# Reordering the overlap of the last attention units with the first WKV rows across the scalar, vector and pool engines

A Trainium2 kernel in raw Bass, reviewed for correctness before it was run.

## The reference

~~~python
import numpy as np
import jax
import jax.numpy as jnp
def _softmax(x, axis=-1):
    return jax.nn.softmax(x, axis=axis)
def _gelu(x):
    return jax.nn.gelu(x, approximate=True)
def _silu(x):
    return jax.nn.silu(x)
def _sigmoid(x):
    return jax.nn.sigmoid(x)
def _layernorm(x, axis=-1, eps=1e-05):
    m = jnp.mean(x, axis=axis, keepdims=True)
    v = jnp.var(x, axis=axis, keepdims=True)
    return (x - m) / jnp.sqrt(v + eps)
def _scatter_add(tgt, idx, src, axis=0):
    return tgt.at[idx].add(src)
def _segment_sum(src, seg, n):
    return jax.ops.segment_sum(src, seg, n)
kernel_name = 'mk_decoder_postln_d1_seqx_r4_c3e902'
def setup_inputs(seed: int=0):
    np.random.seed(seed)
    _w = jnp.asarray
    def _rec_inputs():
        import jax
        import jax.numpy as jnp
        _rk = jax.random.key(seed)
        x = 0.000341 + 1 * jax.random.normal(jax.random.fold_in(_rk, 1), (8, 256, 512), jnp.float32)
        _lenS = 256 - jax.random.randint(jax.random.fold_in(_rk, 7), (8,), 0, max(1, 256 // 4) + 1, jnp.int32)
        _lenS2 = 256 - jax.random.randint(jax.random.fold_in(_rk, 8), (8,), 0, max(1, 256 // 4) + 1, jnp.int32)
        _ctx_2048P = jax.random.normal(jax.random.fold_in(_rk, 11), (8, 16, 512), jnp.float32)
        _ctx_2048c = jax.random.dirichlet(jax.random.fold_in(_rk, 511), 0.3 * jnp.ones((16,), jnp.float32), (8, 256))
        _ctx_2048t = jnp.einsum('bsk,bkd->bsd', _ctx_2048c, _ctx_2048P)
        _ctx_2048t = _ctx_2048t * jax.lax.rsqrt(jnp.mean(jnp.square(_ctx_2048t)) + 1e-12) * 0.953939
        ctx_2048 = -1.47943e-05 + 1.00017 * (_ctx_2048t + 0.3 * jax.random.normal(jax.random.fold_in(_rk, 611), (8, 256, 512), jnp.float32))
        return (x, ctx_2048)
    x, ctx_2048 = _rec_inputs()
    def _L0_attn_setup():
        import jax, jax.numpy as jnp
        import numpy as np
        BLOCK = 64
        key = jax.random.key(seed)
        ks = jax.random.split(key, 6)
        b, n, hid = (2, 1024, 512)
        h, d = (16, 128)
        x = jax.random.normal(ks[0], (b, n, hid), dtype=jnp.float32)
        slope_rate = jax.random.uniform(ks[1], (h, 1, 1), dtype=jnp.float32)
        Wqkv = jax.random.normal(ks[2], (3 * h * d, hid), dtype=jnp.float32) * 0.02
        Wg = jax.random.normal(ks[3], (h * d, hid), dtype=jnp.float32) * 0.02
        norm_w = jnp.ones((h * d,), dtype=jnp.float32)
        Wo = jax.random.normal(ks[4], (hid, h * d), dtype=jnp.float32) * 0.02
        return {'x': x, 'slope_rate': slope_rate, 'Wqkv': Wqkv, 'Wg': Wg, 'norm_w': norm_w, 'Wo': Wo}
    _L0_attn_all = _L0_attn_setup()
    _L0_attn_in = {k: v for k, v in _L0_attn_all.items() if k in ('slope_rate', 'Wqkv', 'Wg', 'norm_w', 'Wo')}
    del _L0_attn_all
    def _L0_xattn_setup():
        import jax, jax.numpy as jnp
        import numpy as np
        def _wkv(time_decay, time_first, k, v):
            w = -jnp.exp(time_decay)
            u = time_first
            B, T, C = k.shape
            aa = jnp.zeros((B, C), dtype=k.dtype)
            bb = jnp.zeros((B, C), dtype=k.dtype)
            pp = jnp.full((B, C), -1e+38, dtype=k.dtype)
            def step(carry, kv_t):
                aa, bb, pp = carry
                kt, vt = kv_t
                ww = u + kt
                q = jnp.maximum(pp, ww)
                e1 = jnp.exp(pp - q)
                e2 = jnp.exp(ww - q)
                y_t = (e1 * aa + e2 * vt) / (e1 * bb + e2)
                ww2 = pp + w
                q2 = jnp.maximum(ww2, kt)
                e1b = jnp.exp(ww2 - q2)
                e2b = jnp.exp(kt - q2)
                new_carry = (e1b * aa + e2b * vt, e1b * bb + e2b, q2)
                return (new_carry, y_t)
            ks = jnp.transpose(k, (1, 0, 2))
            vs = jnp.transpose(v, (1, 0, 2))
            _, ys = jax.lax.scan(step, (aa, bb, pp), (ks, vs))
            return jnp.transpose(ys, (1, 0, 2))
        key = jax.random.key(seed)
        k1, k2, k3, k4 = jax.random.split(key, 4)
        B, T, C = (8, 256, 512)
        return {'batch_size': B, 'seq_len': T, 'embedding_dim': C, 'time_decay': jax.random.normal(k1, (C,), dtype=jnp.float32), 'time_first': jax.random.normal(k2, (C,), dtype=jnp.float32), 'k': jax.random.normal(k3, (B, T, C), dtype=jnp.float32), 'v': jax.random.normal(k4, (B, T, C), dtype=jnp.float32)}
    _L0_xattn_all = _L0_xattn_setup()
    _L0_xattn_in = {k: v for k, v in _L0_xattn_all.items() if k in ('time_decay', 'time_first')}
    del _L0_xattn_all
    def _L0_ffn_setup():
        import jax, jax.numpy as jnp
        import numpy as np
        EPS = 1e-06
        Q_B = 128.0
        def layer_norm(x):
            mean = jnp.mean(x, axis=-1, keepdims=True)
            var = jnp.var(x, axis=-1, keepdims=True)
            return (x - mean) / jnp.sqrt(var + EPS)
        def absmax_quant(x):
            gamma = jnp.max(jnp.abs(x), axis=-1, keepdims=True)
            x_hat = jnp.clip(x * Q_B / gamma, -Q_B + EPS, Q_B - EPS)
            return x_hat * gamma / Q_B
        def ternarize_weights(w):
            gamma = jnp.mean(jnp.abs(w))
            return jnp.sign(jnp.round(w / (gamma + EPS))) * gamma
        def bitlinear(x, w):
            xn = layer_norm(x)
            x_hat = xn + jax.lax.stop_gradient(absmax_quant(xn) - xn)
            w_hat = w + jax.lax.stop_gradient(ternarize_weights(w) - w)
            return jnp.einsum('bsd,od->bso', x_hat, w_hat)
        key = jax.random.key(seed)
        k1, k2, k3 = jax.random.split(key, 3)
        B, S, D = (4, 512, 512)
        x = jax.random.normal(k1, (B, S, D), dtype=jnp.float32)
        w_fc = jax.random.normal(k2, (4 * D, D), dtype=jnp.float32) / np.sqrt(D)
        w_proj = jax.random.normal(k3, (D, 4 * D), dtype=jnp.float32) / np.sqrt(4 * D)
        return {'x': x, 'w_fc': w_fc, 'w_proj': w_proj}
    _L0_ffn_all = _L0_ffn_setup()
    _L0_ffn_in = {k: v for k, v in _L0_ffn_all.items() if k in ('w_fc', 'w_proj')}
    del _L0_ffn_all
    return {'x': x, 'ctx_2048': ctx_2048, 'L0_attn_slope_rate': _L0_attn_in['slope_rate'], 'L0_attn_Wqkv': _L0_attn_in['Wqkv'], 'L0_attn_Wg': _L0_attn_in['Wg'], 'L0_attn_norm_w': _L0_attn_in['norm_w'], 'L0_attn_Wo': _L0_attn_in['Wo'], 'L0_xattn_time_decay': _L0_xattn_in['time_decay'], 'L0_xattn_time_first': _L0_xattn_in['time_first'], 'L0_ffn_w_fc': _L0_ffn_in['w_fc'], 'L0_ffn_w_proj': _L0_ffn_in['w_proj']}
def reference(x, ctx_2048, L0_attn_slope_rate, L0_attn_Wqkv, L0_attn_Wg, L0_attn_norm_w, L0_attn_Wo, L0_xattn_time_decay, L0_xattn_time_first, L0_ffn_w_fc, L0_ffn_w_proj):
    import jax
    import jax.numpy as jnp
    def _L0_attn_ref(x, slope_rate, Wqkv, Wg, norm_w, Wo):
        import jax, jax.numpy as jnp
        import numpy as np
        BLOCK = 64
        b, n, hid = x.shape
        h = slope_rate.shape[0]
        d = Wqkv.shape[0] // (3 * h)
        nb = n // BLOCK
        qkv = jax.nn.silu(x @ Wqkv.T).reshape(b, n, h, 3 * d)
        q, k, v = jnp.split(qkv, 3, axis=-1)
        q = q.transpose(0, 2, 1, 3)
        k = k.transpose(0, 2, 1, 3)
        v = v.transpose(0, 2, 1, 3)
        s = slope_rate.astype(jnp.float32)
        arr = jnp.arange(1, BLOCK + 1, dtype=jnp.float32)
        q_decay = jnp.exp(-s * arr[:, None])
        k_decay = jnp.exp(-s * (BLOCK - arr[:, None]))
        idx = arr[:, None] - arr[None, :]
        diag_decay = jnp.where(idx >= 0, jnp.exp(-s * idx), 0.0)
        block_decay = jnp.exp(-s * BLOCK)
        def chunk(t):
            return t.reshape(b, h, nb, BLOCK, d).transpose(2, 0, 1, 3, 4)
        qc, kc, vc = (chunk(q), chunk(k), chunk(v))
        def step(kv, qkv_blk):
            qi, ki, vi = qkv_blk
            out_nd = jnp.einsum('bhmd,bhde->bhme', qi * q_decay, kv)
            qk = jnp.einsum('bhmd,bhnd->bhmn', qi, ki) * diag_decay
            out_d = jnp.einsum('bhmn,bhne->bhme', qk, vi)
            kv_new = block_decay * kv + jnp.einsum('bhmd,bhme->bhde', ki * k_decay, vi)
            return (kv_new, out_nd + out_d)
        kv0 = jnp.zeros((b, h, d, d), dtype=jnp.float32)
        _, out_blocks = jax.lax.scan(step, kv0, (qc, kc, vc))
        out = out_blocks.transpose(1, 2, 0, 3, 4).reshape(b, h, n, d)
        out = out.transpose(0, 2, 1, 3).reshape(b, n, h * d)
        eps = jnp.finfo(jnp.float32).eps
        rms = jax.lax.rsqrt(jnp.mean(out * out, axis=-1, keepdims=True) + eps)
        out = out * rms * norm_w
        gate = jax.nn.sigmoid(x @ Wg.T)
        return gate * out @ Wo.T
    def _L0_xattn_ref(batch_size, seq_len, embedding_dim, time_decay, time_first, k, v):
        import jax, jax.numpy as jnp
        import numpy as np
        def _wkv(time_decay, time_first, k, v):
            w = -jnp.exp(time_decay)
            u = time_first
            B, T, C = k.shape
            aa = jnp.zeros((B, C), dtype=k.dtype)
            bb = jnp.zeros((B, C), dtype=k.dtype)
            pp = jnp.full((B, C), -1e+38, dtype=k.dtype)
            def step(carry, kv_t):
                aa, bb, pp = carry
                kt, vt = kv_t
                ww = u + kt
                q = jnp.maximum(pp, ww)
                e1 = jnp.exp(pp - q)
                e2 = jnp.exp(ww - q)
                y_t = (e1 * aa + e2 * vt) / (e1 * bb + e2)
                ww2 = pp + w
                q2 = jnp.maximum(ww2, kt)
                e1b = jnp.exp(ww2 - q2)
                e2b = jnp.exp(kt - q2)
                new_carry = (e1b * aa + e2b * vt, e1b * bb + e2b, q2)
                return (new_carry, y_t)
            ks = jnp.transpose(k, (1, 0, 2))
            vs = jnp.transpose(v, (1, 0, 2))
            _, ys = jax.lax.scan(step, (aa, bb, pp), (ks, vs))
            return jnp.transpose(ys, (1, 0, 2))
        assert seq_len <= 256
        return _wkv(time_decay, time_first, k, v)
    def _L0_ffn_ref(x, w_fc, w_proj):
        import jax, jax.numpy as jnp
        import numpy as np
        EPS = 1e-06
        Q_B = 128.0
        def layer_norm(x):
            mean = jnp.mean(x, axis=-1, keepdims=True)
            var = jnp.var(x, axis=-1, keepdims=True)
            return (x - mean) / jnp.sqrt(var + EPS)
        def absmax_quant(x):
            gamma = jnp.max(jnp.abs(x), axis=-1, keepdims=True)
            x_hat = jnp.clip(x * Q_B / gamma, -Q_B + EPS, Q_B - EPS)
            return x_hat * gamma / Q_B
        def ternarize_weights(w):
            gamma = jnp.mean(jnp.abs(w))
            return jnp.sign(jnp.round(w / (gamma + EPS))) * gamma
        def bitlinear(x, w):
            xn = layer_norm(x)
            x_hat = xn + jax.lax.stop_gradient(absmax_quant(xn) - xn)
            w_hat = w + jax.lax.stop_gradient(ternarize_weights(w) - w)
            return jnp.einsum('bsd,od->bso', x_hat, w_hat)
        h = bitlinear(x, w_fc)
        h = jax.nn.gelu(h, approximate=False)
        return bitlinear(h, w_proj)
    x = _layernorm(x + _L0_attn_ref(x, L0_attn_slope_rate, L0_attn_Wqkv, L0_attn_Wg, L0_attn_norm_w, L0_attn_Wo), axis=-1)
    x = _layernorm(x + _L0_xattn_ref(8, 256, 512, L0_xattn_time_decay, L0_xattn_time_first, x, ctx_2048), axis=-1)
    x = _layernorm(x + _L0_ffn_ref(x, L0_ffn_w_fc, L0_ffn_w_proj), axis=-1)
    return x
_drawn_inputs = setup_inputs
def setup_inputs(seed=0):
    import zlib
    import numpy as np
    out = dict(_drawn_inputs(seed))
    spreads = {'L0_attn_norm_w': (1.0, 0.2)}
    factors = {}
    for name, (base, spread) in spreads.items():
        noise = np.random.default_rng([zlib.crc32(name.encode()), seed]).standard_normal(out[name].shape)
        drawn = base * np.exp(spread * noise) if base else spread * noise
        out[name] = jnp.asarray(drawn.astype(out[name].dtype))
    for name, factor in factors.items():
        out[name] = (out[name] * factor).astype(out[name].dtype)
    return out
~~~

## The kernel before

This version passed the check below.

Parts that the change does not touch are left out, as marked.

~~~python
from contextlib import ExitStack
import concourse.bass as bass
from concourse import mybir
P = 128
F32 = mybir.dt.float32
F32R = mybir.dt.float32r
F16 = mybir.dt.float16
ALU = mybir.AluOpType
ACT = mybir.ActivationFunctionType
AX_X = mybir.AxisListType.X
BATCH, SEQ, HID = 8, 256, 512
TOKENS = BATCH * SEQ
HEADS, DH = 16, 128
INNER = 2048
KT = HID // P
FT = INNER // P
GT = 512
GROUPS = TOKENS // GT
TILES = TOKENS // P
BT = SEQ // P
PROJ = 3
PAIRS = HEADS // 2
PER_PAIR = 2 * GROUPS
UNITS = PAIRS * PER_PAIR
CHUNKS = 16
CW = KT * INNER * 2 // CHUNKS
LN_EPS = 1e-5
FFN_EPS = 1e-6
RMS_EPS = 1.1920928955078125e-07
X_SCALE = 64.0
SPLIT_TOP = 32768.0
TINY = 1e-30
H_SCALE = 8.0
ABS_PAIRS = (1, 3)
TERN_PAIRS = (3, 7)
TERN_UNITS = (2, 6)
def decoder_layer(nc, x_t, x_rows, ctx_t, w_heads, slopes, norm_w, decay, first, w_ffn, out):
    with ExitStack() as ctx:
        def sem(name):
            return ctx.enter_context(nc.semaphore(name))
        def sb(name, shape, dt=F32, stack=ctx):
            return stack.enter_context(nc.sbuf_tensor(name, shape, dt))
        bank = [ctx.enter_context(nc.psum_tensor(f"bank{i}", [P, 512], F32)) for i in range(8)]
# ... lines 44 to 81 left out
        NORMS = NX, NR, NH, NO = range(4)
# ... lines 83 to 204 left out
        PJ = bank[0:2]
        SC = bank[2:4]
        OT, VB = bank[4], bank[5]
        YB = bank[6:8]
        Q, K, G = range(PROJ)
        V = PROJ
        XB = SC[1][:, 400:400 + KT]
        WB = SC[1][:, 408:408 + PROJ + 1]
        TR = bank[0:2]
        FC = bank[2:4]
        HT = bank[4:6]
        PR = bank[6:8]
# ... lines 217 to 227 left out
        def _(sp):
# ... lines 229 to 248 left out
            load_w(1)
            for dst, src in ((normw, norm_w), (dec, decay), (fst, first)):
                sp.dma_start(dst[:, :], src).then_inc(small_in, 16)
            sp.wait_ge(wv_split, 1)
# ... lines 253 to 313 left out
        def _(pe):
# ... lines 315 to 545 left out
            def row(b, s, first=False, next_row=True, second_row=True):
                U = UNITS
                for f in range(4):
                    fc(b, 0, f)
                    if first and f == 1:
                        mix(U - 1, PER_PAIR - 1)
                    if first and f >= 2:
                        output(U - 1, PAIRS - 1, 1, 2 * f - 4)
                        output(U - 1, PAIRS - 1, 1, 2 * f - 3)
                if first:
                    pe.wait_ge(sq_added, UNITS)
                    pe.wait_ge(col_ok, 1)
                    square_totals(2, GROUPS)
                    pe.wait_ge(evacuated, PROJ * UNITS)
                if second_row:
                    turn_x1(b + 2, TR, BT * b + BT)
                for f in range(4):
                    fc(b, 1, f)
                    if first and f == 0:
                        pe.wait_ge(gate_done, UNITS)
                        pe.wait_ge(squared, UNITS)
                    if first and f == 1:
                        pe.wait_ge(rms_in_ok, 3)
                    turn_h(b, 0, f)
                if first:
                    pe.wait_ge(y_added, 4 * UNITS)
                proj(b, 0, 0, 2)
                if next_row:
                    turn_back(b + 1, b + 3 if second_row else b + 2, TR)
                turn_h(b, 1, 0)
                turn_h(b, 1, 1)
# ... lines 577 to 599 left out
            for tt in range(4):
                output(UNITS - 2, PAIRS - 1, 0, tt)
            row(0, 0, first=True)
            with pe.Fori(0, (BATCH - 4) // 2) as i:
                row(2 * i + 1, 1)
                row(2 * i + 2, 0)
            row(BATCH - 3, 1)
            row(BATCH - 2, 0, second_row=False)
            row(BATCH - 1, 1, next_row=False, second_row=False)
        @block.scalar
        def _(act):
# ... lines 611 to 652 left out
                fn(k_hi[:, :, :], first_keys(k_t), ACT.Copy).then_inc(k_hi_ok, 1)
            def split_probs(u):
                for b in range(2):
                    act.wait_ge(masked_off, 2 * u + b + 1)
                    fn(p_hi[:, b, :], probs[:, b, 0:SEQ], ACT.Copy).then_inc(p_hi_ok, 1)
            def copy_v(u, t):
                g, i = t // 2, t % 2
                wait(act, mixed, u)
                act.wait_ge(v_evac, u - i + 2)
                fn(v_hi[:, :, :], v_all[:, g % 2, :, i, :].rearrange("p (b j) d -> p b j d", b=2)[:, :, 0, :],
                   ACT.Copy).then_inc(v_hi_ok, 1)
            def copy_key(b, s, turned):
                act.wait_ge(x1_turned, b + 1)
                wait(act, r_ok, 2 * b - 2)
                for c in range(2):
                    fn(key[:, s, 2 * c:2 * c + 2, :], turned[c][:, :].rearrange("p (a b) -> p a b", a=2),
                       ACT.Copy).then_inc(key_ok, 1)
            def exps1(b, s):
                act.wait_ge(key_ok, 2 * b + 2)
                wait(act, scans_ok, 2 * KT * b)
                for c in range(KT):
                    fn(ek1[:, c, :], key[:, s, c, :], ACT.Exp,
                       bias=u_neg[:, c:c + 1]).then_inc(ek1_ok, 1)
            def exps2(b, s):
                wait(act, num_ok, b)
                for c in range(KT):
                    fn(ek2[:, c, :], key[:, s, c, :], ACT.Exp,
                       bias=u_min[:, c:c + 1]).then_inc(ek2_ok, 1)
            def exp_ln_tables():
                nc.scalar.preload_act_table_set('natural_log_exp_and_others')
            def invert(b):
                act.wait_ge(den_ok, b + 1)
                wait(act, y_ok, 2 * b)
                fn(rec[:, :, :], den[:, :, :], ACT.Ln).then_inc(ln_ok, 1)
                act.wait_ge(ln_ok, b + 1)
                fn(rec[:, :, :], rec[:, :, :], ACT.Exp, scale=-1.0).then_inc(inv_ok, 1)
            def unit(p, t, first_pair=False, last_pair=False):
                u = PER_PAIR * p + t
                g, i = t // 2, t % 2
                first_unit = first_pair and t == 0
                lag1 = not first_unit
                evacuate(u, t, Q, first_unit)
                split_q(u)
                if lag1:
                    split_probs(u - 1)
                if first_pair and t in (1, 2, 4):
                    for kt in range(KT):
                        split_x(t // 2 + 1, kt)
                evacuate(u, t, K, first_unit)
                split_k(u)
                if last_pair and t in (4, 5):
                    copy_key(t - 4, t - 4, SC)
                if last_pair and t == 7:
                    second_norm(0, 0, SC)
                if lag1:
                    square(u - 1)
                evacuate(u, t, G, first_unit)
                if first_unit:
                    evacuate_v(1, 1, 0, 0, 0, VB)
                    evacuate_v(2, 1, 0, 0, 1, YB[0])
                elif first_pair and t == 1:
                    evacuate_v(3, 2, 0, 1, 0, VB)
                    evacuate_v(4, 2, 0, 1, 1, YB[0])
                elif not (last_pair and t >= 6):
                    if t < 6:
                        scaled = g + 2 if first_pair else GROUPS + p
                    else:
                        scaled = GROUPS + p + 1
                    evacuate_v(u + 3, scaled, u, (g + 1) % GROUPS, i, VB)
                copy_v(u, t)
                if t < 2 and not first_pair:
                    decay(2 * p + t, t, 2 * (u - 1))
                if first_pair and t == 2:
                    act.wait_ge(small_in, 16 * 3)
                    fn(exp_dec[:, :], dec[:, :], ACT.Exp).then_inc(dec_exp, 1)
                    act.wait_ge(dec_exp, 1)
                    fn(ew[:, :], exp_dec[:, :], ACT.Exp, scale=-1.0).then_inc(ew_ok, 1)
                if last_pair and t == 4:
                    act.wait_ge(bias_ok, 2)
                    exps1(0, 0)
                    exps2(0, 0)
                if last_pair and t == 5:
                    exp_ln_tables()
                    invert(0)
                if last_pair and t == 6:
                    exps1(1, 1)
                    exps2(1, 1)
                if last_pair and t == 7:
                    split_x2(0)
                    input_norm(2)
                    exp_ln_tables()
                    invert(1)
            def pair(p, first_pair=False, last_pair=False):
                for t in range(PER_PAIR):
                    unit(p, t, first_pair, last_pair)
            def split_x2(b):
                for t in range(BT):
                    act.wait_ge(xq_turned, BT * b + t + 1)
                    fn(xq_hi[:, t, :, :], FC[t][:, :].rearrange("p (a b) -> p a b", a=KT), ACT.Copy,
                       scale=X_SCALE).then_inc(xqh_ok, 1)
            def gelu(b, t, f):
                n = BT * b + t
                if f == 0:
                    wait(act, hq_turned, 4 * (n - 1))
                act.wait_ge(fc_done, 4 * n + f + 1)
                fn(hid[:, t, f * 512:(f + 1) * 512], FC[f % 2][:, :], ACT.Gelu, scale=sc_fc[:, t:t + 1],
                   accum_out=hsum[:, t, f:f + 1]).then_inc(gelu_ok, 1)
            def mean(b, t):
                n = BT * b + t
                act.wait_ge(gelu_ok, 4 * n + 4)
                wait(act, pr_read, n - 1)
                fn(hsum_dump[:, :], hsum[:, t, :], ACT.Identity, scale=-1.0 / INNER,
                   accum_out=nmean[:, t:t + 1]).then_inc(mean_ok, 1)
            def variance(b, t):
                n = BT * b + t
                act.wait_ge(mean_ok, n + 1)
                fn(hid_sq[:, :], hid[:, t, :], ACT.Square, bias=nmean[:, t:t + 1],
                   accum_out=hssq[:, t:t + 1]).then_inc(hsq_ok, 1)
            def result_norm(b):
                act.wait_ge(shift_ok[NO], b + 1)
                for t in range(BT):
                    fn(y_out[:, t, :], y_out[:, t, :], ACT.Identity, scale=rstd[:, NO, t:t + 1],
                       bias=nshift[:, NO, t:t + 1]).then_inc(out_ok, 1)
            def second_norm(b, s, turned):
                act.wait_ge(shift_ok[NR], b + 1)
                for t in range(BT):
                    fn(x2[:, s, t, :], turned[t][:, :], ACT.Identity, scale=rstd_r[:, 0, t:t + 1],
                       bias=nshift[:, NR, t:t + 1]).then_inc(x2_ok, 1)
            def input_norm(b):
                act.wait_ge(shift_ok[NX], b - 1)
                for t in range(BT):
                    fn(x1[:, t, :], x1[:, t, :], ACT.Identity, scale=rstd[:, NX, t:t + 1],
                       bias=nshift[:, NX, t:t + 1]).then_inc(x1_ok, 1)
            def split_h(b, t, j):
                n = BT * b + t
                if j == 0:
                    wait(act, pr_done, n - 1)
                act.wait_ge(hq_turned, 4 * n + j + 1)
                fn(hq_hi[:, t, 4 * j:4 * j + 4, :], HT[j % 2][:, :].rearrange("p (a b) -> p a b", a=4),
                   ACT.Identity, scale=h_scale[:, 0:1]).then_inc(hqh_ok, 1)
            def row(b, s, first=False, next_row=True, second_row=True):
                if next_row and not first:
                    invert(b + 1)
                if second_row and not first:
                    input_norm(b + 2)
                act.wait_ge(scfc_ok, b + 1)
                for f in range(4):
                    gelu(b, 0, f)
                    if first and f == 1:
                        square(UNITS - 1)
                mean(b, 0)
                if second_row:
                    copy_key(b + 2, s, TR)
                for f in range(4):
                    gelu(b, 1, f)
                    split_h(b, 0, f)
                    if f == 0:
                        variance(b, 0)
                mean(b, 1)
                variance(b, 1)
                if not first:
                    result_norm(b - 1)
                split_h(b, 1, 0)
                split_h(b, 1, 1)
                if second_row:
                    exp_ln_tables()
                    exps1(b + 2, s)
                if next_row:
                    second_norm(b + 1, 1 - s, TR)
                split_h(b, 1, 2)
                split_h(b, 1, 3)
                if next_row:
                    split_x2(b + 1)
                if second_row:
                    exps2(b + 2, s)
            act.wait_ge(dist_ok, 2)
            act.wait_ge(dve_const, 1)
            decay(0, 0, 0)
            decay(1, 1, 0)
            for kt in range(KT):
                split_x(0, kt)
            pair(0, first_pair=True)
            with act.Fori(1, PAIRS - 1) as p:
                pair(p)
            pair(PAIRS - 1, last_pair=True)
            split_probs(UNITS - 1)
            row(0, 0, first=True)
            with act.Fori(0, (BATCH - 4) // 2) as i:
                row(2 * i + 1, 1)
                row(2 * i + 2, 0)
            row(BATCH - 3, 1)
            row(BATCH - 2, 0, second_row=False)
            row(BATCH - 1, 1, next_row=False, second_row=False)
            result_norm(BATCH - 1)
        @block.vector
        def _(dve):
            v = nc.vector
            stt, tt, ts = v.scalar_tensor_tensor, v.tensor_tensor, v.tensor_scalar
            def bound_x(g, kt0, kt1):
                dve.wait_ge(xraw_in[kt0] if g == 0 else xraw_in[KT + g - 1], 16)
                v.tensor_reduce(xmax[:, g, kt0:kt1], resid[:, 4 * g + kt0:4 * g + kt1, :], axis=AX_X, op=ALU.max,
# ... lines 854 to 926 left out
            def mask(u, i, b):
                dve.wait_ge(scored, 2 * u + b + 1)
                wait(dve, mixed, u)
                tt(probs[:, b, 0:SEQ], SC[b][:, 0:SEQ], decays[:, i, :], ALU.mult).then_inc(masked_off, 1)
                tt(probs[:, b, SEQ:SEQ + P], SC[b][:, SEQ:SEQ + P], decays[:, i, 0:P], ALU.mult).then_inc(masked, 1)
            def split_q(u):
                dve.wait_ge(q_hi_ok, u + 1)
                wait(dve, scored, 2 * u)
                tt(q_lo[:, :], q_t[:, :], q_hi[:, :].bitcast(F32), ALU.subtract).then_inc(q_split, 1)
            def split_k(u):
                dve.wait_ge(k_hi_ok, u + 1)
                tt(k_lo[:, :, :], first_keys(k_t), k_hi[:, :, :].bitcast(F32), ALU.subtract).then_inc(k_split, 1)
            def split_v(u, t):
                g, i = t // 2, t % 2
                dve.wait_ge(v_hi_ok, u + 1)
                tt(v_lo[:, :, :], v_all[:, g % 2, :, i, :].rearrange("p (b j) d -> p b j d", b=2)[:, :, 0, :],
                   v_hi[:, :, :].bitcast(F32), ALU.subtract).then_inc(v_split, 1)
            def split_probs(u):
                for b in range(2):
                    dve.wait_ge(p_hi_ok, 2 * u + b + 1)
                    tt(p_lo[:, b, :], probs[:, b, 0:SEQ], p_hi[:, b, :].bitcast(F32),
                       ALU.subtract).then_inc(p_split, 1)
            def add_y(u, g, t):
                dve.wait_ge(y_done, 4 * u + t + 1)
                if t == 0:
                    wait(dve, y_added, 4 * u)
                tt(resid[:, 4 * g + t, :], resid[:, 4 * g + t, :], YB[t % 2][:, :], ALU.add).then_inc(y_added, 1)
            def gate(u):
                dve.wait_ge(mixed, u + 1)
                dve.wait_ge(evacuated, PROJ * u + G + 1)
                stt(gated[:, :], g_t[:, :], 1.0, OT[:, :], ALU.add, ALU.mult).then_inc(gate_done, 1)
                wait(dve, y_done, 4 * u)
                dve.wait_ge(gate_done, u + 1)
                v.tensor_copy(u_hi[:, :], gated[:, :]).then_inc(u_hi_ok, 1)
                dve.wait_ge(u_hi_ok, u + 1)
                tt(u_lo[:, :], gated[:, :], u_hi[:, :].bitcast(F32), ALU.subtract).then_inc(u_ok, 1)
            def split_x(g, kt):
                dve.wait_ge(x_hi_ok, KT * g + kt + 1)
                stt(x_lo[g][:, kt, :], resid[:, 4 * g + kt, :], xscale[:, g:g + 1], x_hi[g][:, kt, :],
                    ALU.mult, ALU.subtract).then_inc(x_lo_ok, 1)
            def unit(p, t, after_unit, first_pair=False, last_pair=False):
                u = PER_PAIR * p + t
                i = t % 2
                gb = (t - 2) % PER_PAIR // 2
                lag1 = not first_pair or t >= 1
                lag2 = not first_pair or t >= 2
                if lag1:
                    if t in (1, 2):
                        dve.wait_ge(decays_ok, 2 * p + t)
                    mask(u - 1, 1 - i, 0)
                    mask(u - 1, 1 - i, 1)
                    split_v(u - 1, (t - 1) % PER_PAIR)
                if lag2:
                    add_y(u - 2, gb, 0)
                    add_y(u - 2, gb, 1)
                if lag1:
                    split_probs(u - 1)
                split_q(u)
                if t == 0 and not first_pair:
                    bound_w(0, 2 * p + 1, Q, V)
                if last_pair and t in (4, 5):
                    early_input_norm(t - 4)
                if last_pair and t == 5:
                    dve.wait_ge(states0, 1)
                    bb_states(0)
                if last_pair and t == 6:
                    aa_states(0)
                if last_pair and t == 7:
                    second_stats(0, SC)
                    root = second_shift(0)
                if first_pair and t in (1, 2, 4):
                    gx = t // 2 + 1
                    scale_x(gx)
                    dequant_v(gx)
                    split_x(gx, 0)
                    split_x(gx, 1)
                if lag2:
                    add_y(u - 2, gb, 2)
                    add_y(u - 2, gb, 3)
                split_k(u)
                if first_pair and t in (1, 2, 4):
                    split_x(gx, 2)
                    split_x(gx, 3)
                if t == 0 and not first_pair:
                    scale_w(bounds_w(p, 1), 1, Q, V)
                if t == 0 and first_pair:
                    bound_w(0, 1, Q, V)
                    scale_w(4, 1, Q, V)
                if not (t == 7 or last_pair and t == 7):
                    dequant(p, t + 1)
                if t == 0:
                    split_w(p, 1, Q, bounds_w(p, 1))
                if t == 5 and not last_pair:
                    scale_v(bounds_v(p + 1))
                if t == 6 and not last_pair:
                    split_v_weights(p + 1)
                if t == 7 and not last_pair:
                    scale_w(bounds_w(p + 1, 0), 0, Q, V)
                    dequant(p + 1, 0)
                    for j in (Q, K, G):
                        split_w(p + 1, 0, j, bounds_w(p + 1, 0))
                if last_pair and t == 5:
                    mean_squares(1, 2)
                if t in (1, 2):
                    split_wo(p, t - 1)
                if t == 1 and not last_pair:
                    bound_w(0, 2 * p + 2, Q, V)
                if t == 4 and not last_pair:
                    bound_v(p + 1)
                after_unit(t)
                if lag1:
                    gate(u - 1)
                if last_pair and t == 3:
                    mean_squares(0, 1)
                    dve.wait_ge(rms_ok, 1)
                    input_sum(0)
                if last_pair and t == 4:
                    input_sum(1)
                if last_pair and t == 5:
                    dve.wait_ge(rms_ok, 2)
                if last_pair and t == 6:
                    correct(0, 0)
                    correct(0, 1)
                    input_sum(2)
                if last_pair and t == 7:
                    shift(NX, 2)
                    fc_scale(0, root)
                    bb_states(1)
                    split_x2(0)
                if t == 0:
                    for j in (K, G):
                        split_w(p, 1, j, bounds_w(p, 1))
                if first_pair and t in (0, 1, 3):
                    bound_x(1 + (t + 1) // 2, 0, KT)
            def pair(p, after_unit, first_pair=False, last_pair=False):
                for t in range(PER_PAIR):
                    if first_pair and t >= 2 and t % 2 == 0:
                        dve.wait_ge(x_zeroed, t // 2)
                    unit(p, t, after_unit, first_pair, last_pair)
            dve.wait_ge(slopes_in, 16)
            ts(neg_slope[:, :], slope_in[:, :], -1.0, None, ALU.mult).then_inc(dve_const, 1)
            bound_w(1, 0, Q, K)
            bound_x(0, 0, 1)
            scale_w(1, 0, Q, K)
            bound_x(0, 1, 2)
            split_w(0, 0, Q, 1)
            bound_x(0, 2, 3)
            bound_x(0, 3, 4)
            scale_x(0)
            dequant(0, 0, Q, K)
            for kt in range(KT):
                split_x(0, kt)
            bound_w(2, 0, K, V)
            scale_w(2, 0, K, V)
            dequant(0, 0, K, V)
            split_w(0, 0, K, 2)
            split_w(0, 0, G, 2)
            bound_v(0)
            scale_v(3)
            dequant_v(0)
            split_v_weights(0)
            dve.wait_ge(small_in, 16 * 3)
            pair(0, lambda t: None, first_pair=True)
            dve.wait_ge(x_zeroed, GROUPS)
            with dve.Fori(*ABS_PAIRS) as p:
                def magnitude(t):
                    c = PER_PAIR * p - PER_PAIR + t
                    dve.wait_ge(fraw_in, 16 * c + 16)
                    v.tensor_reduce(abs_sum[:, bass.ds(c, 1)], w_raw[:, :], axis=AX_X, op=ALU.add,
                                    apply_absolute_value=True).then_inc(abs_ok, 1)
                pair(p, magnitude)
            dve.wait_ge(abs_ok, CHUNKS)
            v.tensor_reduce(abs_two[:, :], abs_sum[:, :].rearrange("p (a b) -> p a b", a=2), axis=AX_X,
                            op=ALU.add).then_inc(abs_two_ok, 1)
            dve.wait_ge(gamma_ok, 1)
            half_n = 0.5 / (HID * INNER)
            for k in range(2):
                cols = thr[:, k, :].rearrange("p (a b) -> p a b", a=2)
                src = SC[0][:, 0:2].rearrange("p (a b) -> p a b", b=1).broadcast_to([P, 2, CHUNKS // 2])
                sign = (1.0, -1.0)[k]
# ... lines 1107 to 1150 left out
            def shift(k, b):
                dve.wait_ge(rstd_ok[k], b + 1)
                stt(nshift[:, k, :], mv[:, k, :, 0], -1.0, rstd[:, k, :], ALU.mult, ALU.mult).then_inc(shift_ok[k], 1)
            def input_sum(b):
                dve.wait_ge(xin_in, 16 * b + 16)
                wait(dve, x1_turned, b)
# ... lines 1157 to 1168 left out
            def bb_state(b, c):
                v.tensor_tensor_scan(bb[:, c, 1:SEQ], ew[:, c:c + 1].broadcast_to([P, SEQ - 1]), ek1[:, c, 0:SEQ - 1], 0.0,
                                     ALU.mult, ALU.add).then_inc(scans_ok, 1)
            def bb_states(b):
                dve.wait_ge(ek1_ok, KT * b + KT)
                for c in range(KT):
                    bb_state(b, c)
            def aa_states(b):
                dve.wait_ge(bv_ok, b + 1)
                for c in range(KT):
                    v.tensor_tensor_scan(aa[:, c, 1:SEQ], ew[:, c:c + 1].broadcast_to([P, SEQ - 1]), t1[:, c, 0:SEQ - 1], 0.0,
                                         ALU.mult, ALU.add).then_inc(scans_ok, 1)
            def correct(b, half):
                c = slice(2 * half, 2 * half + 2)
                dve.wait_ge(miss_ok, b + 1)
# ... lines 1184 to 1216 left out
            def result(b, t, s):
# ... lines 1218 to 1225 left out
                return step(stt(y_out[:, t, :], y_out[:, t, :], sc_pr[:, t:t + 1], x2[:, s, t, :], ALU.mult, ALU.add))
            def row(b, s, first=False, next_row=True, second_row=True, third_row=True):
                if not first:
                    summed = result(b - 1, 1, 1 - s)
                if next_row and not first:
                    aa_states(b + 1)
                if not first:
                    after(summed)
                    bn(NO, 1, y_out[:, 1, :])
                    variances(NO, LN_EPS)
                if first:
                    mean_squares(2, GROUPS)
                split_h(b, 0, 0)
                if next_row:
                    correct(b + 1, 0)
                split_h(b, 0, 1)
                if next_row:
                    correct(b + 1, 1)
                if not first:
                    shift(NO, b - 1)
                split_h(b, 0, 2)
                split_h(b, 0, 3)
                if third_row:
                    input_sum(b + 3)
                if next_row:
                    second_stats(b + 1, TR)
# ... lines 1252 to 1260 left out
                ts(var_e[:, NH, :], hssq[:, :], 1.0 / INNER, FFN_EPS, ALU.mult, ALU.add).then_inc(var_ok[NH], 1)
                if second_row:
                    bb_states(b + 2)
                split_h(b, 1, 2)
                split_h(b, 1, 3)
# ... lines 1266 to 1270 left out
                bn(NO, 0, y_out[:, 0, :])
                if first:
                    dve.wait_ge(rms_ok, 3)
            def mean_squares(g0, g1):
# ... lines 1275 to 1284 left out
            U = UNITS
# ... lines 1286 to 1293 left out
            scale_columns()
            aa_states(1)
            gate(U - 1)
            for t in range(4):
                add_y(U - 1, GROUPS - 1, t)
            row(0, 0, first=True)
            s1 = steps.n
            row_steps = 24
# ... lines 1302 to 1308 left out
            row(BATCH - 3, 1, third_row=False)
            row(BATCH - 2, 0, second_row=False, third_row=False)
            row(BATCH - 1, 1, next_row=False, second_row=False, third_row=False)
            after(result(BATCH - 1, 1, 1))
            bn(NO, 1, y_out[:, 1, :])
# ... lines 1314 to 1316 left out
        def _(pool):
# ... lines 1318 to 1393 left out
            def denominator(b):
                pool.wait_ge(scans_ok, 2 * KT * b + KT)
                pool.wait_ge(ek2_ok, KT * b + KT)
                g_.tensor_tensor(den[:, :, :], bb[:, :, 0:SEQ], ek2[:, :, :], ALU.add).then_inc(den_ok, 1)
            def miss(b):
                pool.wait_ge(inv_ok, b + 1)
                g_.tensor_tensor(den[:, :, :], den[:, :, :], rec[:, :, :], ALU.mult).then_inc(miss_ok, 1)
            def fraction(b, half):
                c = slice(2 * half, 2 * half + 2)
                pool.wait_ge(num_ok, b + 1)
                g_.tensor_tensor(num[:, c, :], num[:, c, :], rec[:, c, :], ALU.mult).then_inc(y_ok, 1)
            def add_key(b, s, half):
                c = slice(2 * half, 2 * half + 2)
                pool.wait_ge(neg_ok, 2 * b + half + 1)
                g_.tensor_tensor(num[:, c, :], key[:, s, c, :], num[:, c, :], ALU.subtract).then_inc(r_ok, 1)
            def row(b, s, first=False, next_row=True, second_row=True, third_row=True):
                if next_row:
                    miss(b + 1)
                    numerator(b + 1)
                if not first:
                    root(NO, b - 1)
                if next_row:
                    fraction(b + 1, 0)
                    fraction(b + 1, 1)
                    add_key(b + 1, 1 - s, 0)
                    add_key(b + 1, 1 - s, 1)
                if first:
                    rms_root(2, GROUPS)
                if third_row:
                    root(NX, b + 3)
                if next_row:
                    second_root(b + 1)
                root(NH, b)
                if second_row:
                    denominator(b + 2)
                    weighted(b + 2)
                    weighted_now(b + 2)
            U = UNITS
            L = U - PER_PAIR
            pair_squares(PAIRS - 1)
            add_squares(L + 1, 1)
            rms_root(0, 1)
            add_squares(L + 2, 2)
            root(NX, 0)
            pool.wait_ge(wo_split, HEADS)
            g_.memset(bb[:, :, 0:1], 1.0).then_inc(states0, 1)
            add_squares(L + 3, 3)
            root(NX, 1)
            denominator(0)
            rms_root(1, 2)
            pool.wait_ge(projected, PROJ * (U - 2))
            weighted(0, val0)
            weighted_now(0, val0)
            add_squares(L + 4, 4)
            numerator(0)
            miss(0)
            fraction(0, 0)
            fraction(0, 1)
            add_key(0, 0, 0)
            add_key(0, 0, 1)
            add_squares(L + 5, 5)
            root(NX, 2)
            second_root(0)
            denominator(1)
            weighted(1, val0)
            weighted_now(1, val0)
            add_squares(L + 6, 6)
            add_squares(U - 1, 7)
            row(0, 0, first=True)
            with pool.Fori(0, (BATCH - 4) // 2) as i:
                row(2 * i + 1, 1)
                row(2 * i + 2, 0)
            row(BATCH - 3, 1, third_row=False)
            row(BATCH - 2, 0, second_row=False, third_row=False)
            row(BATCH - 1, 1, next_row=False, second_row=False, third_row=False)
            root(NO, BATCH - 1)
def kernel(x, ctx_2048, L0_attn_slope_rate, L0_attn_Wqkv, L0_attn_Wg, L0_attn_norm_w, L0_attn_Wo,
           L0_xattn_time_decay, L0_xattn_time_first, L0_ffn_w_fc, L0_ffn_w_proj):
    import numpy as np
    import concourse.bacc as bacc
    from concourse.bass_utils import run_bass_kernel_spmd
    def tiled(w_t):
        return w_t.reshape(-1, P, w_t.shape[1]).transpose(1, 0, 2)
    x = np.asarray(x)
    x_t = tiled(x.reshape(TOKENS, HID).T).reshape(P, KT, GROUPS, GT).transpose(0, 2, 1, 3)
    x_rows = x.reshape(BATCH, BT, P, HID).transpose(0, 2, 1, 3)
    ctx_t = np.asarray(ctx_2048).reshape(BATCH, SEQ, KT, P).transpose(0, 3, 2, 1)
    qkv = np.asarray(L0_attn_Wqkv).reshape(HEADS, 3, DH, KT, P).transpose(0, 4, 1, 3, 2)
    gate = np.asarray(L0_attn_Wg).reshape(HEADS, 1, DH, KT, P).transpose(0, 4, 1, 3, 2)
    wo = np.asarray(L0_attn_Wo).T.reshape(HEADS, P, 1, HID)
    w_heads = np.concatenate([qkv.reshape(HEADS, P, 3, HID), gate.reshape(HEADS, P, 1, HID), wo], axis=2)
    slopes = np.broadcast_to(np.asarray(L0_attn_slope_rate).reshape(1, HEADS), (P, HEADS))
    norm_w = np.asarray(L0_attn_norm_w).reshape(HEADS, P).T
    decay = np.asarray(L0_xattn_time_decay).reshape(KT, P).T
    first = np.asarray(L0_xattn_time_first).reshape(KT, P).T
    w_ffn = np.concatenate([tiled(np.asarray(L0_ffn_w_fc).T).reshape(P, -1),
                            tiled(np.asarray(L0_ffn_w_proj).T).reshape(P, -1)], axis=1)
    w_ffn = w_ffn.reshape(P, CHUNKS, CW).transpose(1, 0, 2)
    laid = {"x_t": x_t, "x_rows": x_rows, "ctx_t": ctx_t, "w_heads": w_heads, "slopes": slopes,
            "norm_w": norm_w, "decay": decay, "first": first, "w_ffn": w_ffn}
    laid = {k: np.ascontiguousarray(a) for k, a in laid.items()}
    nc = bacc.Bacc("TRN2", target_bir_lowering=False, num_devices=1)
    args = {k: nc.dram_tensor(k, a.shape, F32, kind="ExternalInput").ap() for k, a in laid.items()}
    out = nc.dram_tensor("out", (BATCH, P, BT, HID), F32, kind="ExternalOutput").ap()
    decoder_layer(nc, **args, out=out)
    r = run_bass_kernel_spmd(nc, [laid], core_ids=[0])
    got = np.asarray(r.results[0]["out"])
    return got.transpose(0, 2, 1, 3).reshape(BATCH, SEQ, HID)
~~~

## The change

The change retimes the tail of the attention phase so that the WKV work for batch rows 0 and 1 starts earlier under the last two units. Row 1's exponentials, row 0's numerator scan and its correction move ahead of squares, residual adds and gating. Row 2's input sum moves into the last unit, beside an earlier denominator scan for row 1. Pool forms the miss term before the numerator, and in the steady FFN rows the input normalisation moves behind the first two GELUs so that they start sooner.

~~~diff
--- before.py
+++ after.py
@@ -701,8 +701,11 @@
                 evacuate(u, t, K, first_unit)
                 split_k(u)
                 if last_pair and t in (4, 5):
                     copy_key(t - 4, t - 4, SC)
+                if last_pair and t == 6:
+                    exps1(1, 1)
+                    exps2(1, 1)
                 if last_pair and t == 7:
                     second_norm(0, 0, SC)
                 if lag1:
                     square(u - 1)
@@ -733,11 +736,8 @@
                     exps2(0, 0)
                 if last_pair and t == 5:
                     exp_ln_tables()
                     invert(0)
-                if last_pair and t == 6:
-                    exps1(1, 1)
-                    exps2(1, 1)
                 if last_pair and t == 7:
                     split_x2(0)
                     input_norm(2)
                     exp_ln_tables()
@@ -792,13 +792,13 @@
                    ACT.Identity, scale=h_scale[:, 0:1]).then_inc(hqh_ok, 1)
             def row(b, s, first=False, next_row=True, second_row=True):
                 if next_row and not first:
                     invert(b + 1)
-                if second_row and not first:
-                    input_norm(b + 2)
                 act.wait_ge(scfc_ok, b + 1)
                 for f in range(4):
                     gelu(b, 0, f)
+                    if second_row and not first and f == 1:
+                        input_norm(b + 2)
                     if first and f == 1:
                         square(UNITS - 1)
                 mean(b, 0)
                 if second_row:
@@ -975,8 +975,10 @@
                         dve.wait_ge(decays_ok, 2 * p + t)
                     mask(u - 1, 1 - i, 0)
                     mask(u - 1, 1 - i, 1)
                     split_v(u - 1, (t - 1) % PER_PAIR)
+                if last_pair and t == 6:
+                    aa_states(0)
                 if lag2:
                     add_y(u - 2, gb, 0)
                     add_y(u - 2, gb, 1)
                 if lag1:
@@ -988,10 +990,8 @@
                     early_input_norm(t - 4)
                 if last_pair and t == 5:
                     dve.wait_ge(states0, 1)
                     bb_states(0)
-                if last_pair and t == 6:
-                    aa_states(0)
                 if last_pair and t == 7:
                     second_stats(0, SC)
                     root = second_shift(0)
                 if first_pair and t in (1, 2, 4):
@@ -1033,8 +1033,14 @@
                     bound_w(0, 2 * p + 2, Q, V)
                 if t == 4 and not last_pair:
                     bound_v(p + 1)
                 after_unit(t)
+                if last_pair and t == 6:
+                    correct(0, 0)
+                    correct(0, 1)
+                if last_pair and t == 7:
+                    bb_states(1)
+                    input_sum(2)
                 if lag1:
                     gate(u - 1)
                 if last_pair and t == 3:
                     mean_squares(0, 1)
@@ -1043,16 +1049,11 @@
                 if last_pair and t == 4:
                     input_sum(1)
                 if last_pair and t == 5:
                     dve.wait_ge(rms_ok, 2)
-                if last_pair and t == 6:
-                    correct(0, 0)
-                    correct(0, 1)
-                    input_sum(2)
                 if last_pair and t == 7:
                     shift(NX, 2)
                     fc_scale(0, root)
-                    bb_states(1)
                     split_x2(0)
                 if t == 0:
                     for j in (K, G):
                         split_w(p, 1, j, bounds_w(p, 1))
@@ -1444,10 +1445,10 @@
             pool.wait_ge(projected, PROJ * (U - 2))
             weighted(0, val0)
             weighted_now(0, val0)
             add_squares(L + 4, 4)
+            miss(0)
             numerator(0)
-            miss(0)
             fraction(0, 0)
             fraction(0, 1)
             add_key(0, 0, 0)
             add_key(0, 0, 1)
~~~

## The check

The check is the build for the chip, then a run in the instruction-level simulator with its race detector on. The run must end, and the outputs must be finite and agree with the reference within bounds. The ways it can end:

A. it passes
B. a data race: two accesses to the same memory (SBUF, PSUM or DRAM) that nothing orders, a PSUM bank conflict among them
C. a semaphore race: a wait that different increments can meet, or an increment or clear that is not ordered with a wait and can change what the wait sees
D. deadlock or hang: instructions wait on each other for ever, whether the build finds the cycle, the simulator stops, or the run times out
E. NaN or inf turns up in an output or on the way
F. wrong values: finite, but they differ from the reference by more than the check allows
G. a read of memory that was never written or still holds another tile's data, or an access out of bounds
H. the build refuses the kernel: no space, an operand or instruction that the hardware rules do not allow, or a check of the builder such as low-precision accumulation
I. the chip stops the program with an error

## The review, before the run

Constants: `UNITS` = 64. The last pair holds units 56 to 63, so t=6 is u=62 and t=7 is u=63. The Trainium skill's architecture overview says that each engine runs its own instruction stream and meets the others only through semaphores. Each move is therefore checked against the unchanged order of the other streams.

**ACT t=6, `exps1(1, 1)` and `exps2(1, 1)` earlier.**
- They need `key_ok` 4, `scans_ok` 8 and `num_ok` 1.
- `scans_ok` 8 needs `aa_states(0)`, now directly after `split_v(61)` on DVE. ACT's own `split_probs(61)` has already seen `masked_off`, and `copy_v(61)` ran at t=5, so DVE gets there.
- `bv_ok` needs pool's `weighted(0, val0)` behind `projected` ≥ 186, which is units 0 to 61. These are projected before ACT evacuates unit 62.
- `num_ok` needs `add_squares(L + 4, 4)`, fed by `square(60)` at t=5, and `miss(0)`, fed by `invert(0)` at t=5.
- Nothing here needs the delayed `square(61)`. Safe.

**Overwrites of `ek1` and `ek2`.** The waits inside the helpers are unchanged, so the ordering moves with them.

**Pool `miss(0)` before `numerator(0)`.** This is the order `row` already uses. `fraction` still waits on `num_ok`, and `inv_ok` is seen earlier. Safe.

**DVE t=6, `correct(0, *)` before `gate(61)`.** It needs `miss_ok` and the fractions. Pool reaches both without `gate(61)`. Safe.

**DVE t=7, `bb_states(1)` before `gate(62)`.** It needs `ek1_ok` ≥ 8, supplied by ACT at t=6. Pool's `denominator(0)` read of `bb` precedes `weighted(0)`, whose `bv_ok` leads to `scans_ok` 8 and then to `exps1(1, 1)`. Safe.

**ACT row, `input_norm(b + 2)` after `gelu(b, 0, 1)`.** PE issues all of `fc(b, 0, f)` before `turn_x1(b + 2, ...)`. GELUs 0 and 1 therefore do not wait on the normalised rows. Safe.

**DVE, `input_sum(2)` moved from t=6 to t=7.** This is the least trustworthy place.
- Data is fine: batch row 2 lies in group 1, whose last `add_y` (unit 59) ran at t=5, and `rms_ok` 2 was awaited there.
- Order is not fine. Pool's list is unchanged: `add_squares(L + 5, 5)`, `root(NX, 2)`, `second_root(0)`, `denominator(1)`.
- `root(NX, 2)` needs row 2's variance. The bodies of `root` and `input_sum` are partly hidden. At t=3 and t=4, though, `input_sum(0)` and `input_sum(1)` are the only visible DVE producers for `root(NX, 0)` and `root(NX, 1)`. So `root(NX, 2)` must wait for the third count on `var_ok[NX]`, which `input_sum(2)` supplies.
- DVE at t=7 runs `second_stats(0, SC)` and `root = second_shift(0)` first, and only after `after_unit(t)` reaches `bb_states(1)` and `input_sum(2)`.
- `second_shift(0)` produces the `nshift[:, NR, ...]` that `second_norm` pairs with `rstd_r`, so it needs the result of pool's `second_root(0)`.

The cycle is as follows:
1. DVE waits in `second_shift(0)` for `second_root(0)`.
2. Pool cannot reach `second_root(0)`, because it waits in `root(NX, 2)` for the third NX variance.
3. That variance comes from `input_sum(2)`, which sits behind `second_shift(0)` on DVE.

ACT then stops in `second_norm(0, 0, SC)` on `shift_ok[NR]` ≥ 1, and PE follows.

The old code ran `input_sum(2)` at the end of t=6, before `second_stats`, matching pool. `row` keeps the same agreement: `input_sum(b + 3)` then `second_stats(b + 1, TR)` on DVE, `root(NX, b + 3)` then `second_root(b + 1)` on pool. Only the changed unit breaks it. The cure is to keep `input_sum(2)` ahead of `second_shift(0)`, or to swap the two pool roots.

The remaining doubt is the hidden bodies: a `second_shift` that did not wait for pool would break the cycle. A race from buffers aliased in hidden lines is a smaller risk. Arithmetic is unchanged, so numerics are a minor concern.

Chances: A 6%, B 4%, C 1%, D 86%, E 0.5%, F 1%, G 0.5%, H 0.5%, I 0.5%.

Forecast: D

## The result

The version deadlocked.

~~~text
DeadlockException: Deadlock detected!
simulate(): machine quiescent with 53 timeline(s) still parked — deadlock:
  core 0 I-10905: parked on SemWait { wait: SyncWait { sync_type: semaphore, id: 184, ant_name: Some("var_ok0"), wait_mode: sem_ge_imm, wait_value: Some(3), wait_reg: None }, receive_overhead_ns: 35 }
  core 0 I-10907: parked on DeviceAcquire { device: Engine { engine: Pool, component: WAIT_STAGE }, role: OTHER, parts: DeviceParts { mask: 65535, mode: 0 } }
  core 0 I-10909: parked on DeviceAcquire { device: Engine { engine: Pool, component: WAIT_STAGE }, role: OTHER, parts: DeviceParts { mask: 65535, mode: 0 } }
  core 0 I-232: parked on SemWait { wait: SyncWait { sync_type: semaphore, id: 150, ant_name: Some("masked"), wait_mode: sem_ge_imm, wait_value: Some(128), wait_reg: None }, receive_overhead_ns: 0 }
  core 0 I-4469: parked on DeviceAcquire { device: Engine { engine: PE, component: WAIT_STAGE }, role: OTHER, parts: DeviceParts { mask: 65535, mode: 0 } }
  core 0 I-4469: parked on SemWait { wait: SyncWait { sync_type: semaphore, id: 209, ant_name: Some("x2_ok"), wait_mode: sem_ge_imm, wait_value: Some(1), wait_reg: None }, receive_overhead_ns: 29 }
  core 0 I-4470: parked on DeviceAcquire { device: Engine { engine: PE, component: WAIT_STAGE }, role: OTHER, parts: DeviceParts { mask: 65535, mode: 0 } }
  core 0 I-4471: parked on DeviceAcquire { device: Engine { engine: PE, component: WAIT_STAGE }, role: OTHER, parts: DeviceParts { mask: 65535, mode: 0 } }
  core 0 I-4472: parked on DeviceAcquire { device: Engine { engine: PE, component: WAIT_STAGE }, role: OTHER, parts: DeviceParts { mask: 65535, mode: 0 } }
  core 0 I-4474: parked on DeviceAcquire { device: Engine { engine: PE, component: WAIT_STAGE }, role: OTHER, parts: DeviceParts { mask: 65535, mode: 0 } }
  core 0 I-4475: parked on DeviceAcquire { device: Engine { engine: PE, component: WAIT_STAGE }, role: OTHER, parts: DeviceParts { mask: 65535, mode: 0 } }
  core 0 I-4476: parked on DeviceAcquire { device: Engine { engine: PE, component: WAIT_STAGE }, role: OTHER, parts: DeviceParts { mask: 65535, mode: 0 } }
  core 0 I-4477: parked on DeviceAcquire { device: Engine { engine: PE, component: WAIT_STAGE }, role: OTHER, parts: DeviceParts { mask: 65535, mode: 0 } }
  core 0 I-4483: parked on DeviceAcquire { device: Engine { engine: PE, component: WAIT_STAGE }, ro
~~~

## The repair

A later version passed the same check. Against the failing version:

~~~diff
--- before.py
+++ after.py
@@ -1447,20 +1447,20 @@
             weighted_now(0, val0)
             add_squares(L + 4, 4)
             miss(0)
             numerator(0)
             fraction(0, 0)
             fraction(0, 1)
             add_key(0, 0, 0)
             add_key(0, 0, 1)
             add_squares(L + 5, 5)
+            second_root(0)
             root(NX, 2)
-            second_root(0)
             denominator(1)
             weighted(1, val0)
             weighted_now(1, val0)
             add_squares(L + 6, 6)
             add_squares(U - 1, 7)
             row(0, 0, first=True)
             with pool.Fori(0, (BATCH - 4) // 2) as i:
                 row(2 * i + 1, 1)
                 row(2 * i + 2, 0)
~~~

## Why

The fault is the new place of `input_sum(2)` on the vector engine, set against an unchanged list on pool.

Vector order in the last unit (t=7 of the last pair):
1. `second_stats(0, SC)`
2. `root = second_shift(0)`
3. later, after `after_unit(t)`: `bb_states(1)`, then `input_sum(2)`.

Pool order at the matching point: `add_squares(L + 5, 5)`, `root(NX, 2)`, `second_root(0)`, `denominator(1)`.

Before the change, `input_sum(2)` stood at the end of t=6, ahead of `second_stats(0, SC)`. Both engines then treated row 2's input norm first and row 0's second norm after it. The change reversed that order on the vector engine only.

The cycle follows:
- Pool stands in `root(NX, 2)`. The message shows I-10905 parked on `var_ok0` with wait value 3. `NORMS = NX, NR, NH, NO = range(4)` makes index 0 the input norm. Two of its counts belong to rows 0 and 1, and the third comes with `input_sum(2)`.
- On the vector engine `input_sum(2)` comes after `second_shift(0)`, which needs what `second_root(0)` produces.
- On pool `second_root(0)` comes after `root(NX, 2)`, so neither engine can go on.

The other parked lines are consequences:
- I-4469 waits for `x2_ok` ≥ 1, and the message also parks it in the PE wait stage. The first `x2_ok` count comes from `second_norm(0, 0, SC)`. That call starts with `act.wait_ge(shift_ok[NR], b + 1)`, which the stopped vector engine cannot satisfy.
- I-232 waits for `masked` ≥ 128. Each `mask` call adds one and there are two calls per unit. Through t=7 the vector engine has masked units 0 to 62, which is 126. The last two counts belong to unit 63 and lie beyond the stop.
- The entries parked on the Pool and PE wait stages are most simply read as instructions queued behind these waits.

The repair consists of one swap on pool: `second_root(0)` now precedes `root(NX, 2)`, and every line of it bears on the fault. `second_root(0)` needs `second_stats(0, SC)`, which the vector engine issues before `second_shift(0)`. `second_shift(0)` then completes, the vector engine reaches `input_sum(2)`, and `root(NX, 2)` gets its third count. `denominator(1)`, after both, needs `scans_ok` ≥ 12, and `bb_states(1)` supplies it before `input_sum(2)`. This is a cure: no wait was weakened and the two engines agree on the order again.

The passing version keeps every other move of the change: the earlier `exps1(1, 1)`, `exps2(1, 1)`, `aa_states(0)`, `correct(0, *)` and `bb_states(1)`, the swapped `miss(0)`, and the later `input_norm(b + 2)`. None of them caused the hang.

Moving `input_sum(2)` ahead of `second_shift(0)` on the vector engine should break the same cycle; not run.

Not settled: the bodies of `second_shift`, `second_root`, `root` and part of `input_sum` are left out, and the message is cut before any wait that it ties to the vector or scalar engine appears. The semaphore the vector engine waits on is therefore inferred. That swapping the two pool calls alone ends the deadlock supports the inference strongly.

## On a chip

It would hang on a chip as well, because the cycle is in the fixed order of the two instruction streams and in their semaphore waits, not in timing. The Trainium skill's page "Debugging Trainium Hangs" lists an unsatisfiable set of dependencies or semaphore waits as a cause of a hang; no chip run is shown.

## The review in hindsight

The forecast was right, and the cycle it laid out agrees with the printed part of the tool's message. The step that decided it was to follow `input_sum(2)` past `second_stats(0, SC)` and `second_shift(0)`, and then to read pool's unchanged `root(NX, 2)` before `second_root(0)`. From this the review predicted pool's wait for the third count on `var_ok[NX]`, and the tool printed `var_ok0` with wait value 3.

Comparing with `row`, where the vector engine and pool keep the same order of the two norms, confirmed that only the changed unit disagreed. The review also named the swap of the two pool roots as a cure, which is the repair that passed. It marked the hidden body of `second_shift` as the remaining doubt, and that body is still not visible.

The moves it called safe all remain in the passing version.

## What to carry to other kernels

When a step moves past another step on one engine, list the partner steps on every engine that exchanges semaphores with it, and where a list has them in another order, check that the waits close no cycle. Two producer and consumer exchanges between the same two in-order engines deadlock when one engine does A then B while the other needs B finished before it can supply what A waits for. A data check of the moved step alone does not find this: here the data of `input_sum(2)` was ready, and only its place behind another wait was wrong. A steady loop that already runs the same steps shows one order on which the engines agree; the repair here uses the opposite order, on both engines.
